# A change to a kernel

A Trainium2 kernel in raw Bass. Each change is traced through the code before it is run; then its result is given, and at the end why.

## The inputs

The reference program's inputs, by name, type and shape:

~~~text
L0_attn_x: float32 [8, 512, 256]
L0_attn_Wq: float32 [256, 256]
L0_attn_bq: float32 [256]
L0_attn_Wk: float32 [256, 256]
L0_attn_bk: float32 [256]
L0_attn_Wv: float32 [256, 256]
L0_attn_bv: float32 [256]
L0_attn_Wo: float32 [256, 256]
L0_attn_bo: float32 [256]
L0_attn_R: float32 [16, 16]
L0_ffn_wg: float32 [256, 8]
L0_ffn_w1: float32 [8, 256, 1024]
L0_ffn_b1: float32 [8, 1024]
L0_ffn_w2: float32 [8, 1024, 256]
L0_ffn_b2: float32 [8, 256]
~~~

## The kernel

This version passes the check below. Parts that the changes do not touch are left out, as marked.

~~~python
from contextlib import ExitStack
import concourse.bass as bass
from concourse import mybir
F32 = mybir.dt.float32
BF16 = mybir.dt.bfloat16
F16 = mybir.dt.float16
I32 = mybir.dt.int32
ALU = mybir.AluOpType
ACT = mybir.ActivationFunctionType
AX = mybir.AxisListType
P = 128
HEAD_DIM = 16
EPS_LN = 1e-5
EPS_Z = 1e-8
CAPACITY_FACTOR = 1.25
FAR = 1.0e6
C_GATE, C_ID, C_SHIFT, C_RSTD, EXTRA = 0, 1, 2, 3, 4
W_SCALE, H_SCALE = 64.0, 8.0
def macaron_kernel(nc, x, Wq, bq, Wk, bk, Wv, bv, Wo, bo, R, wg, w1, b1, w2, b2, out):
    NBAT, SEQ, D = x.shape
    E, _, F = w1.shape
    T = NBAT * SEQ
    KD = D // P
    NJ = SEQ // P
    FM = F // P
    CAP = int(CAPACITY_FACTOR * T / E)
    NS = CAP // P
    HALF = CAP // 2
    SLOTS = E * CAP
    ROW = D + EXTRA
    QSCALE = 1.0 / float(HEAD_DIM) ** 0.5
    GT, ID, SHIFT, RSTD = D + C_GATE, D + C_ID, D + C_SHIFT, D + C_RSTD
    x_rows = x.rearrange("b s d -> (b s) d")
    out_rows = out.rearrange("b s d -> (b s) d")
    x1_rows = nc.dram_tensor("x1_rows", [T, D], F32).ap()
    routed = [nc.dram_tensor(f"routed{i}", [SLOTS, ROW], F32).ap() for i in range(2)]
    after_ffn = [x1_rows, out_rows]
    with ExitStack() as ctx:
        def sb(name, shape, dt=F32):
            return ctx.enter_context(nc.sbuf_tensor(name, shape, dt))
        def sem(name):
            return ctx.enter_context(nc.semaphore(name))
        def sem2(name):
            return [sem(f"{name}_even"), sem(f"{name}_odd")]
# ... lines 45 to 98 left out
        xe = [sb(f"xe{i}", [P, NS, ROW]) for i in range(2)]
        xs = sb("xs", [P, NS, D])
        arena = sb("arena", [P, FM * CAP])
        def half_precision(words):
            halves = words.bitcast(F16)
            n = halves.shape[-1] // 2
            return [halves[:, i * n:(i + 1) * n] for i in range(2)]
# ... lines 106 to 116 left out
        x1 = [sb(f"x1_{i}", [P, NJ, D]) for i in range(2)]
# ... lines 118 to 125 left out
        def in_spare(block, n):
            return spare[:, block * SEQ:(block + n) * SEQ].rearrange("p (k t) -> p k t", k=n)
# ... lines 128 to 137 left out
        def in_rows(block):
            return spare_rows[:, block * NJ * D:(block + 1) * NJ * D]
# ... lines 140 to 143 left out
        NH = P // HEAD_DIM
# ... lines 145 to 147 left out
        ps = ctx.enter_context(nc.psum_tensor("ps", [P, 8, 512], F32))
        OUT_BANKS = [(2 + i, 3 * i, min(3, NJ * KD - 3 * i)) for i in range((NJ * KD + 2) // 3)]
        def tok_banks(b):
            return ps[:, b:b + 2, :].rearrange("p b (j d) -> p (b j) d", d=D)
# ... lines 152 to 191 left out
        s_rcnt = sem("s_rcnt")
        s_rpm = sem("s_rpm")
        s_rpos = sem("s_rpos")
        s_rslot = sem("s_rslot")
        s_rover = sem("s_rover")
        s_ridx = sem("s_ridx")
        s_rscat_first = sem("s_rscat_first")
        s_rscat = sem2("s_rscat")
        s_keep = sem2("s_keep")
        s_w1 = sem2("s_w1")
        s_w2 = sem2("s_w2")
        s_xe = sem2("s_xe")
        s_xs = sem("s_xs")
        s_yid = sem("s_yid")
        s_xtp = sem("s_xtp")
        s_xhi = sem("s_xhi")
        s_xlo = sem("s_xlo")
        s_w1hi = sem("s_w1hi")
        s_w1lo = sem("s_w1lo")
        s_w2hi = sem("s_w2hi")
        s_w2lo = sem("s_w2lo")
        s_h = sem("s_h")
        s_hf = sem("s_hf")
        s_hhi = sem("s_hhi")
        s_hlo = sem("s_hlo")
        s_y = sem("s_y")
        s_yb = sem("s_yb")
        s_yrow = sem("s_yrow")
        s_yscat = sem2("s_yscat")
        s_ax = sem2("s_ax")
        s_ast = sem("s_ast")
        s_avar = sem("s_avar")
        s_ave = sem("s_ave")
        s_ars = sem("s_ars")
        s_ash = sem("s_ash")
        s_axn = sem("s_axn")
        s_xb = sem("s_xb")
        s_atp = sem("s_atp")
        s_axhi = sem("s_axhi")
        s_axlo = sem("s_axlo")
        s_qkps = sem("s_qkps")
        s_qk = sem("s_qk")
        s_qk2 = sem("s_qk2")
# ... lines 235 to 242 left out
        s_kvps = sem("s_kvps")
        s_kv = sem("s_kv")
        s_ops = sem("s_ops")
        s_o = sem("s_o")
        s_otp = sem("s_otp")
        s_ohi = sem("s_ohi")
        s_olo = sem("s_olo")
        s_yps = sem("s_yps")
        s_aggr_go = sem("s_aggr_go")
        s_scatter_go = sem("s_scatter_go")
        s_split_go = sem("s_split_go")
        LOGITS, COUNTS = [3, 6], [2, 7]
        T_BANKS = [6, 7, 0]
        N_CONST = 13
        ALL_ROUTED = 16 * NJ * NBAT // 2
        ALL_SLOTS = 16 * NS * E // 2
        def steps(eng, first, loop_from, loop_to, last, body):
            for n in range(first, loop_from):
                body(n, n // 2, n)
            with eng.Fori(0, (loop_to - loop_from) // 2) as i:
                for u in range(2):
                    body(loop_from + u + 2 * i, (loop_from + u) // 2 + i, loop_from + u)
            for n in range(loop_to, last):
                body(n, n // 2, n)
        def route_rows(r):
            return rows_first[:, r, :, :] if r < NBAT else rows[r % 2]
        def route_xn(r):
            return xn_first[r % 4] if r < NBAT else r_xn[r % 2]
        def route_mv(r):
            return mv_first[:, r, :, :] if r < NBAT else r_mv[r % 2]
        def route_xT(r):
            return xT_first if r < NBAT and r % 2 == 0 else [r_xT_hi[:, :, :], r_xT_lo[:, :, :]]
        def route_bank(r):
            return 0 if r < NBAT and r % 2 == 0 else 4
        def route_idx(r):
            return idx_first[:, r, :] if r < NBAT else r_idx[r % 2]
        QK_ORDER = [1, 2, 0, 3]
        block = ctx.enter_context(nc.Block())
        @block.sync
        def _(sp):
            def load_rows(n):
                sp.dma_start(rows_first[:, n, :, 0:D],
                             x_rows[n * SEQ:(n + 1) * SEQ, :].rearrange("(j p) d -> p j d", p=P)
                             ).then_inc(s_rx[n], 16)
            def fill(ph):
                sp.dma_start(routed[ph].rearrange("(n p) d -> p n d", p=P),
                             filler[:, :, :].to_broadcast([P, SLOTS // P, ROW])).then_inc(s_fill[ph], 16)
            def load_weights(n, h, r):
                e = n - (r // E) * E
                if r >= 2:
                    sp.wait_ge(s_w1lo, KD * (n - 1))
                sp.dma_start(w1_sb[r % 2][:, :, :],
                             w1[bass.ds(e, 1), :, :].rearrange("e (k p) f -> p (e k) f", p=P)
                             ).then_inc(s_w1[r % 2], 16)
                if r >= 2:
                    sp.wait_ge(s_w2lo, 2 * (n - 1))
                sp.dma_start(w2_sb[r % 2][:, :, :],
                             w2[bass.ds(e, 1), :, :].rearrange("e (m p) d -> p (e m) d", p=P)
                             ).then_inc(s_w2[r % 2], 16)
            def load_slots(n, h, r):
                ph = r // E
                if r >= 2:
                    sp.wait_ge(s_yrow, NS * (n - 1))
                    sp.wait_ge(s_yid, n - 1)
                sp.dma_start(xe[r % 2][:, :, :],
                             routed[ph][bass.ds((n - ph * E) * CAP, CAP), :].rearrange("(s p) d -> p s d", p=P)
                             ).then_inc(s_xe[r % 2], 16)
            def load_both(n, h, r):
                load_weights(n, h, r)
                load_slots(n, h, r)
            load_rows(0)
            load_rows(1)
            for i, w in enumerate((Wq, Wk, Wv, Wo)):
                sp.dma_start(w_raw[:, i, :, :], w.rearrange("(m p) d -> p m d", p=P)).then_inc(s_wload, 16)
            sp.dma_start(bias_rows[0:E * FM, :], b1.rearrange("e (m p) -> (e m) p", p=P)).then_inc(s_wload, 16)
            for i, b in enumerate((bq, bk)):
                lo = E * FM + i * KD
                sp.dma_start(bias_rows[lo:lo + KD, :], b.rearrange("(m p) -> m p", p=P)).then_inc(s_wload, 16)
            sp.dma_start(wg_sb[:, :, :], wg.rearrange("(k p) e -> p k e", p=P)).then_inc(s_wg, 16)
            for n in range(2, NBAT):
                load_rows(n)
            sp.wait_ge(s_const, N_CONST)
            fill(0)
            load_weights(0, 0, 0)
            load_weights(1, 0, 1)
            sp.dma_start(bv_sb[:, 0, :], bv.rearrange("(a d) -> a d", a=1).to_broadcast([P, D])).then_inc(s_bload, 16)
            sp.dma_start(bo_sb[:, 0, :], bo.rearrange("(a d) -> a d", a=1).to_broadcast([P, D])).then_inc(s_bload, 16)
            sp.dma_start(b2_sb[:, :, :].rearrange("p e d -> p (e d)"),
                         b2.rearrange("(a e) d -> a (e d)", a=1).to_broadcast([P, E * D])).then_inc(s_bload, 16)
            sp.wait_ge(s_rzero, 1)
            for hd in range(P // HEAD_DIM):
                at = slice(hd * HEAD_DIM, (hd + 1) * HEAD_DIM)
                sp.dma_start(r_heads[at, at], R).then_inc(s_rload, 16)
            sp.wait_ge(s_rscat_first, 16 * NJ * NBAT)
            load_slots(0, 0, 0)
            load_slots(1, 0, 1)
            sp.dma_start(x1_rows, x_rows).then_inc(s_base, 16)
            fill(1)
            steps(sp, 2, 2, E, E, load_both)
            def load_x1(n, h, r):
                if r >= 2:
                    sp.wait_ge(s_axn, NJ * (n - 1))
                    sp.wait_ge(s_xb, n - 1)
                sp.dma_start(x1[r % 2][:, :, :],
                             x1_rows[bass.ds(n * SEQ, SEQ), :].rearrange("(j p) d -> p j d", p=P)
                             ).then_inc(s_ax[r % 2], 16)
            def store_x2(n, h, r):
                sp.wait_ge(s_x2, 2 * (n + 1))
                sp.dma_start(out_rows[bass.ds(n * SEQ, SEQ), :].rearrange("(j p) d -> p j d", p=P),
                             rows[r % 2][:, :, 0:D]).then_inc(s_keep[r % 2], 16)
            for q in s_yscat:
                sp.wait_ge(q, ALL_SLOTS)
            load_x1(0, 0, 0)
            load_x1(1, 0, 1)
            load_weights(E, E // 2, E)
            load_weights(E + 1, E // 2, E + 1)
            def attention_traffic(n, h, r):
                load_x1(n, h, r)
                store_x2(n - 2, h - 1, r - 2)
            steps(sp, 2, 2, NBAT, NBAT, attention_traffic)
            store_x2(NBAT - 2, NBAT // 2 - 1, NBAT - 2)
            store_x2(NBAT - 1, NBAT // 2 - 1, NBAT - 1)
            for q in s_rscat:
                sp.wait_ge(q, ALL_ROUTED)
            load_slots(E, E // 2, E)
            load_slots(E + 1, E // 2, E + 1)
            steps(sp, E + 2, E + 2, 2 * E, 2 * E, load_both)
            for q in s_keep:
                sp.wait_ge(q, 16 * NBAT // 2)
            for q in s_yscat:
                sp.wait_ge(q, 2 * ALL_SLOTS)
        @block.gpsimd
        def _(pool):
            pool.memset(filler[:, :, :], 0.0).then_inc(s_const, 1)
            pool.memset(ident[:, :], 0.0).then_inc(s_const, 1)
            pool.memset(ones[:, :], 1.0).then_inc(s_const, 1)
            pool.memset(ones_b[:, :], 1.0).then_inc(s_const, 1)
# ... lines 380 to 401 left out
            pool.tensor_copy(kv[:, :, P:P + NH],
                             same_head[:, :].rearrange("p (a h d) -> p a h d", a=1, d=HEAD_DIM)[:, :, :, 0]
                             .to_broadcast([P, KD, NH])).then_inc(s_const, 1)
            pool.tensor_scalar(minus_half_head[:, :], same_head[:, :], -0.5, None, ALU.mult).then_inc(s_const, 1)
            def route_rstd(n, h, r):
                at = route_mv(r)[:, :, 1:2]
                pool.wait_ge(s_rvar, n + 1)
                pool.tensor_tensor(at, at, eps[:, :, None], ALU.add).then_inc(s_rve, 1)
                pool.wait_ge(s_rve, n + 1)
                pool.tensor_tensor(route_rows(r)[:, :, RSTD:RSTD + 1], at, exponent[:, :, None],
                                   ALU.pow).then_inc(s_rrs, 1)
            def route_scatter(n, h, r):
                ph = r // NBAT
                pool.wait_ge(s_fill[ph], 16)
                pool.wait_ge(s_ridx, n + 1)
                pool.wait_ge(s_rgate, n + 1)
                if r >= NBAT:
                    pool.wait_ge(s_rid, n - NBAT + 1)
                else:
                    pool.wait_ge(s_rid_first, 1)
                pool.wait_ge(s_rsh, n + 1)
                pool.sem_inc(s_scatter_go, 1)
                for j in range(NJ):
                    landed = s_rscat_first if ph == 0 else s_rscat[r % 2]
                    pool.indirect_dma_start(routed[ph], bass.IndirectOffsetOnAxis(ap=route_idx(r)[:, j:j + 1], axis=0),
                                            route_rows(r)[:, j, :], None, bounds_check=SLOTS - 1,
                                            oob_is_err=False).then_inc(landed, 16)
            for n in range(NBAT):
                route_rstd(n, n // 2, n)
            for n in range(NBAT):
                route_scatter(n, n // 2, n)
            def w2_high(n, h, r):
                pool.wait_ge(s_w2[r % 2], 16 * (h + 1))
                if r >= 1:
                    pool.wait_ge(s_y, NS * n)
                pool.sem_inc(s_split_go, 1)
                for i in range(2):
                    nc.gpsimd.tensor_scalar(w2_hi[:, i * FM // 2:(i + 1) * FM // 2, :],
                                            w2_sb[r % 2][:, i * FM // 2:(i + 1) * FM // 2, :],
                                            W_SCALE, None, ALU.mult).then_inc(s_w2hi, 1)
            def slots_out(n, h, r):
                ph = r // E
                pool.wait_ge(s_yid, n + 1)
                for s in range(NS):
                    pool.wait_ge(s_yrow, NS * n + s + 1)
                    pool.sem_inc(s_scatter_go, 1)
                    pool.indirect_dma_start(after_ffn[ph],
                                            bass.IndirectOffsetOnAxis(ap=y_idx[r % 2][:, s:s + 1], axis=0),
                                            y_rows[r % 2][:, s, :], None, bounds_check=T - 1,
                                            oob_is_err=False).then_inc(s_yscat[r % 2], 16)
                if r % E != E - 1:
                    w2_high(n + 1, h if r % 2 == 0 else h + 1, r + 1)
            w2_high(0, 0, 0)
            pool.wait_ge(s_base, 16)
            steps(pool, 0, 0, E - 2, E, slots_out)
            def add_bo(n, h, r):
                pool.wait_ge(s_ax[r % 2], 16 * (h + 1))
                if r >= 2:
                    pool.wait_ge(s_x2, 2 * (n - 1))
                pool.tensor_tensor(xb[r % 2][:, :, :], x1[r % 2][:, :, :],
                                   bo_sb[:, :, :].to_broadcast([P, NJ, D]), ALU.add).then_inc(s_xb, 1)
            def norm_rstd(n, h, r):
                at = a_mv[:, :, 1:2]
                pool.wait_ge(s_avar, n + 1)
                pool.tensor_tensor(at, at, eps[:, :, None], ALU.add).then_inc(s_ave, 1)
                pool.wait_ge(s_ave, n + 1)
                if r >= 1:
                    pool.wait_ge(s_axn, NJ * n)
                pool.tensor_tensor(a_rs[:, :, 1:2], at, exponent[:, :, None], ALU.pow).then_inc(s_ars, 1)
            def attend(n, h, r):
                hb = h - 1 if r % 2 == 0 else h
                if r >= 2:
                    route_scatter(NBAT + n - 2, NBAT // 2 + h - 1, NBAT + r - 2)
                if r < NBAT - 1:
                    norm_rstd(n + 1, h, r + 1)
                if r < NBAT:
                    add_bo(n, h, r)
                if 1 <= r <= NBAT:
                    route_rstd(NBAT + n - 1, NBAT // 2 + hb, NBAT + r - 1)
# ... lines 481 to 488 left out
        def _(act):
# ... lines 490 to 495 left out
            nc.scalar.mul(qk_bias[:, :], ps[:, 4, E * FM:E * FM + 2 * KD], QSCALE).then_inc(s_wT, 1)
            def route_norm(n, h, r):
                at = route_rows(r)
                act.wait_ge(s_rsh, n + 1)
                if r >= NBAT + 2:
                    act.wait_ge(s_rtp, n - 1)
                elif 4 <= r < NBAT:
                    act.wait_ge(s_rtp, n - 3)
                for j in range(NJ):
                    nc.scalar.activation(route_xn(r)[:, j, :], at[:, j, 0:D], ACT.Identity,
                                               scale=at[:, j, RSTD:RSTD + 1], bias=at[:, j, SHIFT:SHIFT + 1]
                                               ).then_inc(s_rxn, 1)
            def route_evacuate(n, h, r):
                act.wait_ge(s_rtp, n + 1)
                if r >= NBAT:
                    act.wait_ge(s_rlg, n)
                elif r >= 2:
                    act.wait_ge(s_rlg, n - 1)
                for k in range(KD):
                    nc.scalar.copy(route_xT(r)[0][:, k, :], ps[:, route_bank(r) + k, :]).then_inc(s_rxhi, 1)
            def route_exp(n, h, r):
                act.wait_ge(s_rdl, n + 1)
                if r >= 1:
                    act.wait_ge(s_rsum, n)
                nc.scalar.activation(r_ex[:, :, :], r_dl[:, :, :], ACT.Exp,
                                     scale=1.0 / W_SCALE).then_inc(s_rex, 1)
            for n in range(4):
                route_norm(n, n // 2, n)
                if n == 1:
                    route_evacuate(0, 0, 0)
            for n in range(NBAT):
                if n + 1 < NBAT:
                    route_evacuate(n + 1, (n + 1) // 2, n + 1)
                if n + 4 < NBAT:
                    route_norm(n + 4, (n + 4) // 2, n + 4)
                route_exp(n, n // 2, n)
            def slots_T(n, h, r):
                for c in range((NS + 1) // 2):
                    w = min(2, NS - 2 * c) * P
                    act.wait_ge(s_xtp, 3 * n + c + 1)
                    nc.scalar.copy(xT_hi[:, :, 2 * c * P:2 * c * P + w],
                                   ps[:, T_BANKS[c], :].rearrange("p (k t) -> p k t", k=KD)[:, :, 0:w]
                                   ).then_inc(s_xhi, 1)
            def w1_high(n, h, r):
                act.wait_ge(s_w1[r % 2], 16 * (h + 1))
                if r >= 1:
                    act.wait_ge(s_h, FM * n)
                for k in range(KD):
                    nc.scalar.activation(w1_hi[:, k, :], w1_sb[r % 2][:, k, :], ACT.Copy,
                                         scale=W_SCALE).then_inc(s_w1hi, 1)
            def relu(n, h, r):
                if r >= 1:
                    act.wait_ge(s_y, NS * n)
                for m in range(FM):
                    act.wait_ge(s_h, FM * n + m + 1)
# ... lines 551 to 558 left out
            def expert(n, h, r):
                relu(n, h, r)
                if r % E != E - 1:
                    slots_T(n + 1, h, r + 1)
                    w1_high(n + 1, h if r % 2 == 0 else h + 1, r + 1)
# ... lines 564 to 566 left out
            def norm(n, h, r):
                act.wait_ge(s_ash, n + 1)
                if r >= 1:
                    act.wait_ge(s_atp, n)
                for j in range(NJ):
                    nc.scalar.activation(a_xn[:, j, :], x1[r % 2][:, j, :], ACT.Identity,
                                         scale=a_rs[:, j, 1:2], bias=a_rs[:, j, 0:1]).then_inc(s_axn, 1)
# ... lines 574 to 624 left out
        def _(pe):
# ... lines 626 to 638 left out
            def product(dst, pairs):
                for i, (stationary, moving) in enumerate(pairs):
                    mm = nc.tensor.matmul(dst, stationary, moving, start=(i == 0), stop=(i == len(pairs) - 1))
                return mm
            def rows_T(n, h, r):
                b = route_bank(r)
                if r > NBAT:
                    pe.wait_ge(s_rxlo, KD * n)
                elif 2 <= r < NBAT:
                    pe.wait_ge(s_rxlo, KD * (n - 1))
                for j in range(NJ):
                    pe.wait_ge(s_rxn, NJ * n + j + 1)
                    for k in range(KD):
                        mm = nc.tensor.transpose(ps[:, b + k, j * P:(j + 1) * P],
                                                 route_xn(r)[:, j, k * P:(k + 1) * P], ident[:, :])
                mm.then_inc(s_rtp, 1)
            def logits(n, h, r):
                pe.wait_ge(s_rxlo, KD * (n + 1))
                if r >= 1:
                    pe.wait_ge(s_rdl, n)
                    pe.wait_ge(s_req, n)
                x_hi, x_lo = route_xT(r)
                for j in range(NJ):
                    mm = product(ps[:, LOGITS[r // NBAT], j * E:(j + 1) * E],
                                 [(x[:, k, j * P:(j + 1) * P], w[:, k, :]) for k in range(KD)
                                  for x, w in ((x_hi, wg_hi), (x_hi, wg_lo), (x_lo, wg_hi), (x_lo, wg_lo))])
                mm.then_inc(s_rlg, 1)
            def counts(n, h, r):
                pe.wait_ge(s_roh, n + 1)
                if r % NBAT == 0:
                    pe.wait_ge(s_zero, r // NBAT + 1)
                else:
                    pe.wait_ge(s_rseen, n - r // NBAT)
                if r >= 1:
                    pe.wait_ge(s_rpm, n)
                oh = r_oh[r % 2]
                dst = ps[:, COUNTS[r // NBAT], 0:NJ * E].rearrange("p (j e) -> p j e", e=E)
                nc.tensor.matmul(dst, upto[:, :], oh[:, :, :], start=True, stop=False)
                nc.tensor.matmul(dst, ones_b[:, :], r_seen[r % 2][:, :, :].to_broadcast([P, NJ, E]),
                                 start=False, stop=False)
                for back in range(1, NJ):
                    mm = nc.tensor.matmul(dst[:, back:NJ, :], ones_b[:, :], oh[:, 0:NJ - back, :],
                                          start=False, stop=(back == NJ - 1))
                mm.then_inc(s_rcnt, 1)
            rows_T(0, 0, 0)
            for n in range(NBAT + 1):
                if n + 1 < NBAT:
                    rows_T(n + 1, (n + 1) // 2, n + 1)
                if n < NBAT:
                    logits(n, n // 2, n)
                if n >= 1:
                    counts(n - 1, (n - 1) // 2, n - 1)
            def slots_T(n, h, r):
                pe.wait_ge(s_xs, n + 1)
                for c in range((NS + 1) // 2):
                    if c == 2 and r % E:
                        pe.wait_ge(s_hf, FM * n - 1)
                    for s in range(2 * c, min(2 * c + 2, NS)):
                        for k in range(KD):
                            at = k * 2 * P + (s - 2 * c) * P
                            mm = nc.tensor.transpose(ps[:, T_BANKS[c], at:at + P],
                                                     xs[:, s, k * P:(k + 1) * P], ident[:, :])
                    mm.then_inc(s_xtp, 1)
            def hidden(n, h, r):
                pe.wait_ge(s_xlo, 3 * n + 3)
                pe.wait_ge(s_w1lo, KD * (n + 1))
                for m in range(FM):
                    if r >= 1 or m >= 2:
                        pe.wait_ge(s_hf, FM * n + m - 1)
                    b = 2 * (m % 2)
                    parts = [(w1_hi, xT_hi), (w1_hi, xT_lo), (w1_lo, xT_hi)]
                    for k in range(KD):
                        for i, (w_part, x_part) in enumerate(parts):
                            for a in range(2):
                                mm = nc.tensor.matmul(ps[:, b + a, 0:HALF], w_part[:, k, m * P:(m + 1) * P],
# ... lines 714 to 716 left out
            def expert_out(n, h, r):
                pe.wait_ge(s_hhi, FM * (n + 1))
                pe.wait_ge(s_w2lo, 2 * (n + 1))
                for s in range(NS):
                    if r >= 1 or s >= 2:
                        pe.wait_ge(s_yb, NS * n + s - 1)
                    b = 4 + s % 2 if r % 2 == 0 else 4 + (s + 1) % 2
                    for w_part in (w2_hi, w2_lo):
# ... lines 725 to 733 left out
            def expert(n, h, r):
                hidden(n, h, r)
                if r % E != E - 1:
                    slots_T(n + 1, h, r + 1)
                expert_out(n, h, r)
# ... lines 739 to 837 left out
        def _(dve):
# ... lines 839 to 841 left out
            nc.vector.tensor_copy(rows_first[:, :, :, ID].rearrange("p n j -> p n j"),
                                  ids[:, :].rearrange("p (n j) -> p n j", j=NJ)).then_inc(s_rid_first, 1)
            def route_stats(n, h, r):
                x_at = route_rows(r)
                if r < NBAT:
                    dve.wait_ge(s_rx[r], 16)
                for j in range(NJ):
                    if r >= NBAT:
                        dve.wait_ge(s_x2, 2 * (n - NBAT) + j // 2 + 1)
                    ins = nc.vector.bn_stats(r_st[r % 2][:, j, :], x_at[:, j, 0:D])
                ins.then_inc(s_rst, 1)
                if r >= NBAT:
                    nc.vector.tensor_copy(x_at[:, :, ID:ID + 1],
                                          ids[:, bass.ds((n - NBAT) * NJ, NJ)][:, :, None]).then_inc(s_rid, 1)
                dve.wait_ge(s_rst, n + 1)
                if r > NBAT:
                    dve.wait_ge(s_rrs, n)
                dve.sem_inc(s_aggr_go, 1)
                for j in range(NJ):
                    ins = nc.vector.bn_aggr(route_mv(r)[:, j, :], r_st[r % 2][:, j, :])
                ins.then_inc(s_rvar, 1)
            def route_low(n, h, r):
                hi, lo = route_xT(r)
                for k in range(KD):
                    dve.wait_ge(s_rxhi, KD * n + k + 1)
                    nc.vector.tensor_tensor(lo[:, k, :], ps[:, route_bank(r) + k, :], hi[:, k, :],
                                            ALU.subtract).then_inc(s_rxlo, 1)
            def route_shift(n, h, r):
                x_at = route_rows(r)
                dve.wait_ge(s_rrs, n + 1)
                nc.vector.scalar_tensor_tensor(out=x_at[:, :, SHIFT:SHIFT + 1], in0=route_mv(r)[:, :, 0:1],
                                               scalar=-1.0, in1=x_at[:, :, RSTD:RSTD + 1],
                                               op0=ALU.mult, op1=ALU.mult).then_inc(s_rsh, 1)
            def route_choose(n, h, r):
                lg = ps[:, LOGITS[r // NBAT], 0:NJ * E].rearrange("p (j e) -> p j e", e=E)
# ... lines 877 to 888 left out
                nc.vector.tensor_tensor(r_sc[:, :, :], r_eq[:, :, :], rank[:, None, :].to_broadcast(wide),
                                        ALU.mult).then_inc(s_rsc, 1)
                dve.wait_ge(s_rsc, n + 1)
                nc.vector.tensor_reduce(best[:, :], r_sc[:, :, :], AX.X, ALU.max).then_inc(s_rbest, 1)
# ... lines 893 to 897 left out
            def route_seen(n, h, r):
                oh, seen, nxt = r_oh[r % 2], r_seen[r % 2], r_seen[1 - r % 2]
                if r % NBAT == NBAT - 1:
                    return
                dve.wait_ge(s_roh, n + 1)
                with nc.allow_low_precision(reason="counts up to 4, exact in bfloat16"):
                    nc.vector.tensor_reduce(r_sumj[:, :], oh[:, :, :].rearrange("p j e -> p e j"), AX.X,
                                            ALU.add).then_inc(s_rsumj, 1)
                skipped = r // NBAT
                dve.wait_ge(s_rsumj, n + 1 - skipped)
                if r >= 1:
                    dve.wait_ge(s_rcnt, n)
                if r % NBAT == 0:
                    dve.wait_ge(s_zero, r // NBAT + 1)
                nc.vector.tensor_tensor(nxt[:, 0, :], seen[:, 0, :], r_sumj[:, :], ALU.add).then_inc(s_rseen, 1)
            def route_place(n, h, r):
                x_at = route_rows(r)
                dve.wait_ge(s_rex, n + 1)
                nc.vector.tensor_reduce(r_sum[:, :], r_ex[:, :, :], AX.X, ALU.add).then_inc(s_rsum, 1)
                dve.wait_ge(s_rsum, n + 1)
                nc.vector.reciprocal(r_inv[:, :], r_sum[:, :]).then_inc(s_rinv, 1)
                dve.wait_ge(s_rcnt, n + 1)
                nc.vector.tensor_tensor(r_pm[:, :, :], r_oh[r % 2][:, :, :],
                                        ps[:, COUNTS[r // NBAT], 0:NJ * E].rearrange("p (j e) -> p j e", e=E),
                                        ALU.mult).then_inc(s_rpm, 1)
                dve.wait_ge(s_rinv, n + 1)
                nc.vector.tensor_scalar(x_at[:, :, GT:GT + 1], r_inv[:, :, None], 0.5, None,
                                        ALU.mult).then_inc(s_rgate, 1)
                dve.wait_ge(s_rpm, n + 1)
                nc.vector.tensor_reduce(r_pos[:, :], r_pm[:, :, :], AX.X, ALU.add).then_inc(s_rpos, 1)
                dve.wait_ge(s_rpos, n + 1)
                nc.vector.scalar_tensor_tensor(out=r_slot[:, :], in0=r_best[r % 2][:, :], scalar=-float(CAP),
                                               in1=r_pos[:, :], op0=ALU.mult, op1=ALU.add).then_inc(s_rslot, 1)
                nc.vector.tensor_scalar(r_over[:, :], r_pos[:, :], float(CAP), FAR, ALU.is_gt,
                                        ALU.mult).then_inc(s_rover, 1)
                dve.wait_ge(s_rslot, n + 1)
                dve.wait_ge(s_rover, n + 1)
                nc.vector.scalar_tensor_tensor(out=route_idx(r)[:, :], in0=r_slot[:, :], scalar=float(SLOTS - 1),
                                               in1=r_over[:, :], op0=ALU.add, op1=ALU.add).then_inc(s_ridx, 1)
            def projections_low():
                for i in range(4):
                    dve.wait_ge(s_wT, i + 1)
                    nc.vector.scalar_tensor_tensor(out=wT_lo[:, i, :, :].rearrange("p k d -> p (k d)"),
                                                   in0=ps[:, i, :], scalar=W_SCALE,
                                                   in1=wT_hi[:, i, :, :].rearrange("p k d -> p (k d)"),
                                                   op0=ALU.mult, op1=ALU.subtract).then_inc(s_wTlo, 1)
                dve.wait_ge(s_wg, 16)
                nc.vector.tensor_scalar(wg_hi[:, :, :], wg_sb[:, :, :], W_SCALE, None, ALU.mult).then_inc(s_wghi, 1)
                dve.wait_ge(s_wghi, 1)
                nc.vector.scalar_tensor_tensor(out=wg_lo[:, :, :], in0=wg_sb[:, :, :], scalar=W_SCALE,
                                               in1=wg_hi[:, :, :], op0=ALU.mult, op1=ALU.subtract).then_inc(s_wglo, 1)
            for n in range(NBAT + 1):
                if n == 2:
                    projections_low()
                if n < NBAT:
                    route_stats(n, n // 2, n)
                if n >= 1:
                    route_shift(n - 1, (n - 1) // 2, n - 1)
            route_low(0, 0, 0)
            for n in range(NBAT + 1):
                if n + 1 < NBAT:
                    route_low(n + 1, (n + 1) // 2, n + 1)
                if n < NBAT:
                    route_choose(n, n // 2, n)
                    route_seen(n, n // 2, n)
                if n >= 1:
                    route_place(n - 1, (n - 1) // 2, n - 1)
            def slots_norm(n, h, r):
                at = xe[r % 2]
                dve.wait_ge(s_xe[r % 2], 16 * (h + 1))
                if r >= 1:
                    dve.wait_ge(s_xtp, 3 * n)
                for s in range(NS):
                    ins = nc.vector.tensor_scalar(xs[:, s, :], at[:, s, 0:D], at[:, s, RSTD:RSTD + 1],
                                                  at[:, s, SHIFT:SHIFT + 1], ALU.mult, ALU.add)
                ins.then_inc(s_xs, 1)
                if r >= 2:
                    dve.wait_ge(s_yscat[r % 2], 16 * NS * h)
                nc.vector.tensor_copy(y_idx[r % 2][:, :, None], at[:, :, ID:ID + 1]).then_inc(s_yid, 1)
            def w1_low(n, h, r):
                for k in range(KD):
                    dve.wait_ge(s_w1hi, KD * n + k + 1)
                    nc.vector.scalar_tensor_tensor(out=w1_lo[:, k, :], in0=w1_sb[r % 2][:, k, :], scalar=W_SCALE,
                                                   in1=w1_hi[:, k, :], op0=ALU.mult,
                                                   op1=ALU.subtract).then_inc(s_w1lo, 1)
            def w2_low(n, h, r, i):
                at = slice(i * FM // 2, (i + 1) * FM // 2)
                dve.wait_ge(s_w2hi, 2 * n + i + 1)
                nc.vector.scalar_tensor_tensor(out=w2_lo[:, at, :], in0=w2_sb[r % 2][:, at, :], scalar=W_SCALE,
                                               in1=w2_hi[:, at, :], op0=ALU.mult,
                                               op1=ALU.subtract).then_inc(s_w2lo, 1)
            def slots_T_low(n, h, r):
                for c in range((NS + 1) // 2):
                    w = min(2, NS - 2 * c) * P
                    dve.wait_ge(s_xhi, 3 * n + c + 1)
                    nc.vector.tensor_tensor(xT_lo[:, :, 2 * c * P:2 * c * P + w],
                                            ps[:, T_BANKS[c], :].rearrange("p (k t) -> p k t", k=KD)[:, :, 0:w],
                                            xT_hi[:, :, 2 * c * P:2 * c * P + w], ALU.subtract).then_inc(s_xlo, 1)
            def h_low(n, h, r, m):
                dve.wait_ge(s_hf, FM * n + m + 1)
                nc.vector.tensor_tensor(hT_lo[:, m, :], h_full[:, m % 2, :], hT_hi[:, m, :],
                                        ALU.subtract).then_inc(s_hlo, 1)
            def slots_add(n, h, r):
                at = xe[r % 2]
                for s in range(NS):
                    q = s % 2 if r % 2 == 0 else (s + 1) % 2
                    dve.wait_ge(s_y, NS * n + s + 1)
                    if r >= 1 or s >= 2:
                        dve.wait_ge(s_yrow, NS * n + s - 1)
                    nc.vector.scalar_tensor_tensor(out=y_b[:, q, :], in0=ps[:, 4 + q, 0:D],
                                                   scalar=1.0 / (H_SCALE * W_SCALE),
                                                   in1=b2_sb[:, bass.ds(n - (r // E) * E, 1), :].rearrange(
                                                       "p e d -> p (e d)"),
                                                   op0=ALU.mult, op1=ALU.add).then_inc(s_yb, 1)
                    dve.wait_ge(s_yb, NS * n + s + 1)
                    nc.vector.scalar_tensor_tensor(out=y_rows[r % 2][:, s, :], in0=y_b[:, q, :],
                                                   scalar=at[:, s, GT:GT + 1], in1=at[:, s, 0:D],
                                                   op0=ALU.mult, op1=ALU.add).then_inc(s_yrow, 1)
            def expert(n, h, r):
                hn = h if r % 2 == 0 else h + 1
                for m in range(FM):
                    h_low(n, h, r, m)
                    if m in (FM // 2 - 1, FM // 2 + 1):
                        w2_low(n, h, r, (m - FM // 2 + 1) // 2)
                    if m == FM // 2 and r % E != E - 1:
                        slots_norm(n + 1, hn, r + 1)
                if r % E != E - 1:
                    slots_T_low(n + 1, hn, r + 1)
                    w1_low(n + 1, hn, r + 1)
                slots_add(n, h, r)
            dve.wait_ge(s_bload, 48)
            w1_low(0, 0, 0)
            slots_norm(0, 0, 0)
            slots_T_low(0, 0, 0)
            steps(dve, 0, 2, E - 2, E, expert)
            def norm_stats(n, h, r):
                dve.wait_ge(s_ax[r % 2], 16 * (h + 1))
                for j in range(NJ):
                    ins = nc.vector.bn_stats(a_st[:, j, :], x1[r % 2][:, j, :])
                ins.then_inc(s_ast, 1)
                dve.wait_ge(s_ast, n + 1)
                dve.sem_inc(s_aggr_go, 1)
                for j in range(NJ):
                    ins = nc.vector.bn_aggr(a_mv[:, j, :], a_st[:, j, :])
                ins.then_inc(s_avar, 1)
            def norm_shift(n, h, r):
                dve.wait_ge(s_ars, n + 1)
                if r >= 1:
                    dve.wait_ge(s_axn, NJ * n)
                nc.vector.scalar_tensor_tensor(out=a_rs[:, :, 0:1], in0=a_mv[:, :, 0:1], scalar=-1.0,
                                               in1=a_rs[:, :, 1:2], op0=ALU.mult, op1=ALU.mult).then_inc(s_ash, 1)
            def attend(n, h, r):
                early, late, placed = r < NBAT, 1 <= r <= NBAT, r >= 2
                b, rb = n - 1, r - 1
                hb = h - 1 if r % 2 == 0 else h
                hn = h if r % 2 == 0 else h + 1
                if r < NBAT - 1:
                    norm_stats(n + 1, hn, r + 1)
                if late:
# ... lines 1057 to 1059 left out
                    nc.vector.tensor_tensor(kv[:, :, 0:P], ps[:, 2, 0:D].rearrange("p (m e) -> p m e", e=P),
                                            same_head[:, None, :].to_broadcast([P, KD, P]),
                                            ALU.mult).then_inc(s_kv, 1)
                if early:
                    for k in range(KD):
# ... lines 1065 to 1070 left out
                if late:
                    def out_blocks(bank, blocks):
                        return ps[:, bank, 0:blocks * (P + NH)].rearrange("p (g c) -> p g c", c=P + NH)
                    dve.wait_ge(s_ops, b + 1)
                    for bank, first, blocks in OUT_BANKS:
                        nc.vector.tensor_scalar(zt[:, first:first + blocks, :], out_blocks(bank, blocks)[:, :, P:P + NH],
                                                EPS_Z, None, ALU.add).then_inc(s_zt, 1)
                    dve.wait_ge(s_zt, len(OUT_BANKS) * (b + 1))
                    nc.vector.reciprocal(zr[:, :, :], zt[:, :, :]).then_inc(s_z, 1)
# ... lines 1080 to 1082 left out
                    for bank, first, blocks in OUT_BANKS:
                        ins = nc.vector.tensor_tensor(
# ... lines 1085 to 1087 left out
                            zr[:, first:first + blocks, :, None].to_broadcast([P, blocks, NH, HEAD_DIM]), ALU.mult)
                    ins.then_inc(s_o, 1)
                if placed:
                    route_place(NBAT + n - 2, h, NBAT + r - 2)
                if early:
                    for i, c in enumerate(QK_ORDER):
# ... lines 1094 to 1096 left out
                        nc.vector.tensor_scalar(qk[:, c, :], ps[:, 4 + c, :], QSCALE / W_SCALE, qk_bias[:, c:c + 1],
                                                ALU.mult, ALU.add).then_inc(s_qk, 1)
                if late:
                    for k in range(KD):
# ... lines 1101 to 1103 left out
                if early:
# ... lines 1105 to 1107 left out
                    nc.vector.scalar_tensor_tensor(out=vt[r % 2][:, :, :], in0=tok_banks(2), scalar=1.0 / W_SCALE,
                                                   in1=bv_sb[:, :, :].to_broadcast([P, NJ, D]),
                                                   op0=ALU.mult, op1=ALU.add).then_inc(s_v, 1)
                if r < NBAT - 1:
                    norm_shift(n + 1, hn, r + 1)
                if late:
# ... lines 1114 to 1117 left out
                    for i in range(2):
                        at = slice(2 * i, 2 * i + 2)
                        dve.wait_ge(s_yps, 2 * b + i + 1)
                        nc.vector.scalar_tensor_tensor(out=rows[rb % 2][:, at, 0:D], in0=tok_banks(0)[:, at, :],
                                                       scalar=1.0 / W_SCALE, in1=xb[rb % 2][:, at, :],
                                                       op0=ALU.mult, op1=ALU.add).then_inc(s_x2, 1)
                    route_stats(NBAT + b, NBAT // 2 + hb, NBAT + rb)
                    route_shift(NBAT + b, NBAT // 2 + hb, NBAT + rb)
# ... lines 1126 to 1137 left out
_INS = ["L0_attn_x", "L0_attn_Wq", "L0_attn_bq", "L0_attn_Wk", "L0_attn_bk", "L0_attn_Wv", "L0_attn_bv",
        "L0_attn_Wo", "L0_attn_bo", "L0_attn_R", "L0_ffn_wg", "L0_ffn_w1", "L0_ffn_b1", "L0_ffn_w2", "L0_ffn_b2"]
_OUTS = [((8, 512, 256), "float32")]
def kernel(**inputs):
# ... lines 1142 to 1147 left out
    for name in _INS:
        a = _np.ascontiguousarray(inputs[name])
        arrays[f"in_{name}_dram"] = a
        args.append(nc.dram_tensor(f"in_{name}_dram", a.shape, _mybir.dt.from_np(a.dtype), kind="ExternalInput").ap())
    for i, (shape, dtype) in enumerate(_OUTS):
        dt = _mybir.dt.from_np(_np.dtype(dtype))
        args.append(nc.dram_tensor(f"out_{i}_dram", shape, dt, kind="ExternalOutput").ap())
# ... lines 1155 to 1159 left out
~~~

## The check

Each version is built for the chip and then run in the instruction-level simulator with its race detector on. The run must end, and the outputs must be finite and agree with the reference within bounds. A version can fail by a data race, a semaphore race, a deadlock, NaN or inf, wrong values, a read of memory that it has not written, or a refusal by the build. The simulator fills memory that was never written with NaN and refuses most reads of bytes that still belong to an earlier tile. The race detector takes semaphore waits and drains, with what follows from them, as order. Queue order serves between TensorE's matmuls and transposes, except in the row-tile case below; on another engine it does not order a compute instruction's write after an earlier compute instruction's read, whatever the distance. It also counts as data races, when nothing orders them, two engines on one PSUM bank and 32-partition quadrant, reads included; two matmuls from different row tiles of one tiling mode into one bank and quadrant; and two Pool instructions in which different Q7 cores both read or both write the same 16 partitions, the cores being counted from each operand's start partition. A wait on an engine's compute instruction covers its earlier compute instructions. Most reads of SBUF or PSUM bytes last written under another tensor's name are refused, padding included.

## Change 1, to the kernel above

~~~diff
--- before.py
+++ after.py
@@ -201,6 +201,7 @@
         s_w1 = sem2("s_w1")
         s_w2 = sem2("s_w2")
         s_xe = sem2("s_xe")
+        s_xe_first = [sem(f"s_xe_first{i}") for i in range(2)]
         s_xs = sem("s_xs")
         s_yid = sem("s_yid")
         s_xtp = sem("s_xtp")
@@ -219,6 +220,7 @@
         s_yrow = sem("s_yrow")
         s_yscat = sem2("s_yscat")
         s_ax = sem2("s_ax")
+        s_ax_first = [sem(f"s_ax_first{i}") for i in range(2)]
         s_ast = sem("s_ast")
         s_avar = sem("s_avar")
         s_ave = sem("s_ave")
@@ -252,6 +254,9 @@
         s_scatter_go = sem("s_scatter_go")
         s_split_go = sem("s_split_go")
         LOGITS, COUNTS = [3, 6], [2, 7]
+        SLOT_PIECES = [(0, 2), (2, NS)]
+        ROW_PIECES = [(0, NJ // 2), (NJ // 2, NJ)]
+        AHEAD = 5
         T_BANKS = [6, 7, 0]
         N_CONST = 13
         ALL_ROUTED = 16 * NJ * NBAT // 2
@@ -307,6 +312,11 @@
                 sp.dma_start(xe[r % 2][:, :, :],
                              routed[ph][bass.ds((n - ph * E) * CAP, CAP), :].rearrange("(s p) d -> p s d", p=P)
                              ).then_inc(s_xe[r % 2], 16)
+            def load_first_slots(ph):
+                for i, (lo, hi) in enumerate(SLOT_PIECES):
+                    sp.dma_start(xe[0][:, lo:hi, :],
+                                 routed[ph][lo * P:hi * P, :].rearrange("(s p) d -> p s d", p=P)
+                                 ).then_inc(s_xe_first[i], 16)
             def load_both(n, h, r):
                 load_weights(n, h, r)
                 load_slots(n, h, r)
@@ -319,10 +329,12 @@
                 lo = E * FM + i * KD
                 sp.dma_start(bias_rows[lo:lo + KD, :], b.rearrange("(m p) -> m p", p=P)).then_inc(s_wload, 16)
             sp.dma_start(wg_sb[:, :, :], wg.rearrange("(k p) e -> p k e", p=P)).then_inc(s_wg, 16)
-            for n in range(2, NBAT):
+            for n in range(2, AHEAD):
                 load_rows(n)
             sp.wait_ge(s_const, N_CONST)
             fill(0)
+            for n in range(AHEAD, NBAT):
+                load_rows(n)
             load_weights(0, 0, 0)
             load_weights(1, 0, 1)
             sp.dma_start(bv_sb[:, 0, :], bv.rearrange("(a d) -> a d", a=1).to_broadcast([P, D])).then_inc(s_bload, 16)
@@ -334,7 +346,7 @@
                 at = slice(hd * HEAD_DIM, (hd + 1) * HEAD_DIM)
                 sp.dma_start(r_heads[at, at], R).then_inc(s_rload, 16)
             sp.wait_ge(s_rscat_first, 16 * NJ * NBAT)
-            load_slots(0, 0, 0)
+            load_first_slots(0)
             load_slots(1, 0, 1)
             sp.dma_start(x1_rows, x_rows).then_inc(s_base, 16)
             fill(1)
@@ -352,7 +364,10 @@
                              rows[r % 2][:, :, 0:D]).then_inc(s_keep[r % 2], 16)
             for q in s_yscat:
                 sp.wait_ge(q, ALL_SLOTS)
-            load_x1(0, 0, 0)
+            for i, (lo, hi) in enumerate(ROW_PIECES):
+                sp.dma_start(x1[0][:, lo:hi, :],
+                             x1_rows[lo * P:hi * P, :].rearrange("(j p) d -> p j d", p=P)
+                             ).then_inc(s_ax_first[i], 16)
             load_x1(1, 0, 1)
             load_weights(E, E // 2, E)
             load_weights(E + 1, E // 2, E + 1)
@@ -364,7 +379,9 @@
             store_x2(NBAT - 1, NBAT // 2 - 1, NBAT - 1)
             for q in s_rscat:
                 sp.wait_ge(q, ALL_ROUTED)
-            load_slots(E, E // 2, E)
+            sp.wait_ge(s_yrow, NS * (E - 1))
+            sp.wait_ge(s_yid, E - 1)
+            load_first_slots(1)
             load_slots(E + 1, E // 2, E + 1)
             steps(sp, E + 2, E + 2, 2 * E, 2 * E, load_both)
             for q in s_keep:
@@ -426,10 +443,12 @@
                     pool.indirect_dma_start(routed[ph], bass.IndirectOffsetOnAxis(ap=route_idx(r)[:, j:j + 1], axis=0),
                                             route_rows(r)[:, j, :], None, bounds_check=SLOTS - 1,
                                             oob_is_err=False).then_inc(landed, 16)
-            for n in range(NBAT):
+            for n in range(AHEAD):
                 route_rstd(n, n // 2, n)
             for n in range(NBAT):
                 route_scatter(n, n // 2, n)
+                if n + AHEAD < NBAT:
+                    route_rstd(n + AHEAD, (n + AHEAD) // 2, n + AHEAD)
             def w2_high(n, h, r):
                 pool.wait_ge(s_w2[r % 2], 16 * (h + 1))
                 if r >= 1:
@@ -455,7 +474,11 @@
             pool.wait_ge(s_base, 16)
             steps(pool, 0, 0, E - 2, E, slots_out)
             def add_bo(n, h, r):
-                pool.wait_ge(s_ax[r % 2], 16 * (h + 1))
+                if r == 0:
+                    for q in s_ax_first:
+                        pool.wait_ge(q, 16)
+                else:
+                    pool.wait_ge(s_ax[r % 2], 16 * (h + r % 2))
                 if r >= 2:
                     pool.wait_ge(s_x2, 2 * (n - 1))
                 pool.tensor_tensor(xb[r % 2][:, :, :], x1[r % 2][:, :, :],
@@ -519,16 +542,16 @@
                     act.wait_ge(s_rsum, n)
                 nc.scalar.activation(r_ex[:, :, :], r_dl[:, :, :], ACT.Exp,
                                      scale=1.0 / W_SCALE).then_inc(s_rex, 1)
-            for n in range(4):
+            for n in range(3):
                 route_norm(n, n // 2, n)
                 if n == 1:
                     route_evacuate(0, 0, 0)
             for n in range(NBAT):
                 if n + 1 < NBAT:
                     route_evacuate(n + 1, (n + 1) // 2, n + 1)
-                if n + 4 < NBAT:
-                    route_norm(n + 4, (n + 4) // 2, n + 4)
                 route_exp(n, n // 2, n)
+                if n + 3 < NBAT:
+                    route_norm(n + 3, (n + 3) // 2, n + 3)
             def slots_T(n, h, r):
                 for c in range((NS + 1) // 2):
                     w = min(2, NS - 2 * c) * P
@@ -689,11 +712,11 @@
                 if n >= 1:
                     counts(n - 1, (n - 1) // 2, n - 1)
             def slots_T(n, h, r):
-                pe.wait_ge(s_xs, n + 1)
                 for c in range((NS + 1) // 2):
                     if c == 2 and r % E:
                         pe.wait_ge(s_hf, FM * n - 1)
                     for s in range(2 * c, min(2 * c + 2, NS)):
+                        pe.wait_ge(s_xs, NS * n + s + 1)
                         for k in range(KD):
                             at = k * 2 * P + (s - 2 * c) * P
                             mm = nc.tensor.transpose(ps[:, T_BANKS[c], at:at + P],
@@ -946,10 +969,10 @@
                 dve.wait_ge(s_wghi, 1)
                 nc.vector.scalar_tensor_tensor(out=wg_lo[:, :, :], in0=wg_sb[:, :, :], scalar=W_SCALE,
                                                in1=wg_hi[:, :, :], op0=ALU.mult, op1=ALU.subtract).then_inc(s_wglo, 1)
-            for n in range(NBAT + 1):
+            for n in range(AHEAD + 1):
                 if n == 2:
                     projections_low()
-                if n < NBAT:
+                if n < AHEAD:
                     route_stats(n, n // 2, n)
                 if n >= 1:
                     route_shift(n - 1, (n - 1) // 2, n - 1)
@@ -962,15 +985,23 @@
                     route_seen(n, n // 2, n)
                 if n >= 1:
                     route_place(n - 1, (n - 1) // 2, n - 1)
+                if 1 <= n <= NBAT - AHEAD:
+                    route_stats(n + AHEAD - 1, (n + AHEAD - 1) // 2, n + AHEAD - 1)
+                if 2 <= n <= NBAT - AHEAD + 1:
+                    route_shift(n + AHEAD - 2, (n + AHEAD - 2) // 2, n + AHEAD - 2)
             def slots_norm(n, h, r):
                 at = xe[r % 2]
-                dve.wait_ge(s_xe[r % 2], 16 * (h + 1))
+                ph = r // E
+                if r % E:
+                    dve.wait_ge(s_xe[r % 2], 16 * (h + 1 if r % 2 else h - ph))
                 if r >= 1:
                     dve.wait_ge(s_xtp, 3 * n)
                 for s in range(NS):
-                    ins = nc.vector.tensor_scalar(xs[:, s, :], at[:, s, 0:D], at[:, s, RSTD:RSTD + 1],
-                                                  at[:, s, SHIFT:SHIFT + 1], ALU.mult, ALU.add)
-                ins.then_inc(s_xs, 1)
+                    for i, (lo, hi) in enumerate(SLOT_PIECES):
+                        if r % E == 0 and s == lo:
+                            dve.wait_ge(s_xe_first[i], 16 * (ph + 1))
+                    nc.vector.tensor_scalar(xs[:, s, :], at[:, s, 0:D], at[:, s, RSTD:RSTD + 1],
+                                            at[:, s, SHIFT:SHIFT + 1], ALU.mult, ALU.add).then_inc(s_xs, 1)
                 if r >= 2:
                     dve.wait_ge(s_yscat[r % 2], 16 * NS * h)
                 nc.vector.tensor_copy(y_idx[r % 2][:, :, None], at[:, :, ID:ID + 1]).then_inc(s_yid, 1)
@@ -1031,8 +1062,11 @@
             slots_T_low(0, 0, 0)
             steps(dve, 0, 2, E - 2, E, expert)
             def norm_stats(n, h, r):
-                dve.wait_ge(s_ax[r % 2], 16 * (h + 1))
+                if r >= 1:
+                    dve.wait_ge(s_ax[r % 2], 16 * (h + r % 2))
                 for j in range(NJ):
+                    if r == 0 and j % (NJ // 2) == 0:
+                        dve.wait_ge(s_ax_first[j // (NJ // 2)], 16)
                     ins = nc.vector.bn_stats(a_st[:, j, :], x1[r % 2][:, j, :])
                 ins.then_inc(s_ast, 1)
                 dve.wait_ge(s_ast, n + 1)
~~~

### Trace

1. Hunks in order.
 - Four semaphores: `s_xe_first[0..1]`, `s_ax_first[0..1]`.
 - Constants: `SLOT_PIECES`, `ROW_PIECES`, `AHEAD = 5`.
 - SP: `load_first_slots` loads `xe[0]` in two pieces.
 - SP: row loads 5..7 move behind `fill(0)`.
 - SP: `x1[0]` comes in two pieces, and `load_slots(E)` becomes two waits plus `load_first_slots(1)`.
 - Pool: `route_rstd` 5..7 are interleaved with scatters, and `add_bo` gets new waits.
 - ACT: three norms run ahead instead of four, and the norm follows `route_exp`.
 - PE: `slots_T` waits for `s_xs` per slot.
 - DVE: stats and shifts 5..7 move into the routing loop, `slots_norm` increments `s_xs` per slot with new `xe` waits, and `norm_stats` gets new waits.

2. Sizes. The output is (8, 512, 256), so NBAT=8, SEQ=512, D=256, T=4096, KD=2, NJ=4. `T_BANKS` has three entries and `s_xtp` counts 3 per expert, so NS is 5 or 6. CAP=1.25·4096/E with E=8 gives 640 and NS=5. The pieces are then slots 0-1 and 2-4, and row pieces 0-1 and 2-3. Both pairs cover their tile without overlap. Source rows `lo * P:hi * P` are 0..255 and 256..639, matching `[P, 2, ROW]` and `[P, 3, ROW]`.

3. Do the `s_xe[0]` counts still match? Loads that increment it are n=2,4,6 and then 10,12,14, since n=0 and n=8 go to `s_xe_first`. The wait is `16 * (h - ph)`. At n=2, h=1, it waits for 16; at n=6, h=3, for 48; at n=10, h=5, ph=1, for 64, the fourth increment; at n=14 for 96, the sixth. The odd side keeps `h + 1`: at n=9, h=4, that is 80, the fifth load. The DVE loop in phase 0 has r=2,3, so `slots_norm` sees r=3,4. No looped trace stands for r=0. The phase-1 DVE driver is among the left-out lines; `r % E != E - 1` in `expert` means slots E must be normed by a separate call there.

4. Can two DMAs in flight share a semaphore? The Trainium skill's DMA page warns that early engine increments of a later DMA can satisfy a wait meant for an earlier one. The two pieces use separate semaphores. Second use of `s_xe_first`: `load_first_slots(1)` follows `sp.wait_ge(q, ALL_SLOTS)` on both `s_yscat`, which follow the phase-0 DVE work that waited for 16. On `s_xe[0]`, load n=4 needs `s_yrow` ≥ 15, so expert 2 has consumed its load. This use is ordered.

5. Is `xe[0]` free at load E? The old call with n=8 waited for `s_yrow` ≥ NS·7 = 35 and `s_yid` ≥ 7. The new lines have `NS * (E - 1)` and `E - 1`, the same numbers. Expert 6 is the last reader of `xe[0]`, and its `slots_add` finishes at `s_yrow` = 35. Its normalizing reads precede `s_yid` = 7.

6. `slots_norm` at r=0: s=0 matches lo=0 and waits on piece 0; s=2 matches lo=2 and waits on piece 1; the ID copy over all slots comes later. In phase 1 both waits are for 32. Every read is behind its own piece.

7. `s_xs` now counts 5 per expert. The visible waiter is PE: `NS * n + s + 1`. Expert 0: 1..5; expert 3: 16..20; expert 15: 76..80. One engine increments it in queue order. The old wait for the whole expert also guarded banks 6, 7, 0. Does the first of five increments guard as much? Before slots_T(0), the readers of bank 0 are DVE `route_low(6)` and the ACT evacuation it waits for through `s_rxhi`; both precede the first `tensor_scalar` in DVE order. Before slots_T(E), `route_place` and `route_choose` on banks 7 and 6 and the `tok_banks(0)` read are DVE instructions issued earlier. Between experts, `hidden` waits for `s_xlo` ≥ 3n+3, so the previous transposed banks have been read. Overwriting `xs` still waits for `s_xtp` ≥ 3n, and nothing earlier in the queue is skipped.

8. `s_ax[0]`: increments at n=2,4,6. The waits are `16 * (h + r % 2)`: n=2 gives 16, n=6 gives 48; odd n=1 gives 16, n=7 gives 64. For r=0 Pool waits for both pieces before `tensor_tensor` over all of `x1[0]`; DVE waits for piece 0 at j=0 and piece 1 at j=2. ACT `norm(0)` is behind `s_ash`, hence behind both. The refill of `x1[0]` at n=2 waits for `s_axn` ≥ 4 and `s_xb` ≥ 1. The Pool driver of `attend` is left out; the `r >= 2` guards on reuse only fit a loop that begins at r ≥ 2.

9. DVE routing order. Preloop n=0..5: stats 0..4, shifts 0..4. Pool gives `s_rrs` 1..5 first, so shift(4) is met. Main loop: n=1 ends with stats(5); n=2 with stats(6), shift(5); n=3 with stats(7), shift(6); n=4 with shift(7). All eight appear once and in order, so `s_rst`, `s_rvar`, `s_rsh` keep meaning batch n.

10. Reuse of `r_st`: stats(5) writes `r_st[1]`, read by the aggregation of batch 3. Queue order alone would not order that write. Stats(4) ran `dve.wait_ge(s_rst, 5)` on an instruction later than that aggregation, and that wait covers it. Stats(6) is covered by the wait for 6 in stats(5), and stats(8) by the wait for 8. `mv_first[:, r]` is distinct per batch.

11. Does DVE against Pool deadlock? shift(5) needs `s_rrs` ≥ 6 from rstd(5), behind scatter(0). Scatter(0) needs `s_ridx` ≥ 1, `s_rgate` ≥ 1 and `s_rsh` ≥ 1; place(0) is in DVE trip 1, before. Rstd(5) also needs `s_rvar` ≥ 6 from stats(5), in trip 1. shift(6) needs rstd(6), behind scatter(1), which needs place(1) in trip 2; shift(7) needs place(2), trip 3. `s_fill[0]` is raised by SP, whose wait on `s_const` is met by constants set up before Pool's routing. No cycle here.

12. ACT and PE. ACT: norm 0, 1, evacuate 0, norm 2; trip 0: evacuate 1, exp 0, norm 3. Evacuate 1 needs rows_T(1), which needs norm 1. exp(0) needs `s_rdl` ≥ 1 from choose(0), fed by logits(0), which comes before rows_T(2) on PE. Trip 1: evacuate 2 needs rows_T(2), norm 2 done; exp(1) needs `s_rsum` ≥ 1 from place(0), whose `s_rex` ≥ 1 is exp(0). Trip 2: rows_T(3) needs norm 3, done in trip 0; exp(2) needs choose(2) and `s_rsum` 2; then norm(5) waits for `s_rsh` ≥ 6. DVE reaches shift(5) after place(1), which needs exp(1) and counts(1); PE reaches counts(1) after rows_T(3) and logits(2), all available.

13. Middle and last trips: in trip 3 norm(6) needs shift(6), after place(2), whose exp(2) is past and whose counts(2) follows rows_T(4) with norm(4) from trip 1. In trip 4 norm(7) needs shift(7), after place(3), which needs exp(3) and counts(3); counts(3) follows rows_T(5), norm(5) from trip 2. Trip 7: exp(7) with no norm. Reuse of `xn_first[r % 4]` keeps `s_rtp` ≥ n-3. The lag of three norms is exactly enough. Parts of `route_choose` are left out; its new neighbours use none of its visible buffers.

14. Row loads 5..7 after `fill(0)`: each has its own `s_rx[n]`, waited for in `route_stats`; the scatter of n follows `s_rsh`, hence the load. Four more semaphores stand against the 256 on the core, of which some are reserved; the printed set is below that. New DMA operands are ordinary slices.

15. Weighing: every count and each cross-engine ring closed. The riskiest new access is stats(5) rewriting `r_st[1]` late, closed by `dve.wait_ge(s_rst, n + 1)` in stats(4); next is the DVE-Pool ring, closed by `place` preceding `shift` in each trip. What remains is the left-out drivers. The forecast is a pass.

Verdict before the run: it passes the check (chance of passing: 88 in 100).

### Result

The version passed the check.

## Why change 1 passed

A near version deadlocked:

~~~text
DeadlockException: Deadlock detected!
simulate(): machine quiescent with 12 timeline(s) still parked — deadlock:
  Core 0: DVE waits for ACT, ACT waits for DVE.
  The program has branches, so an instruction said to be still to come may never run.
  Core 0: DVE is stuck at I-6837 (TensorTensor, kernel.py:890): s_rxhi (Sem133) is 6 and must be >= 7. ACT I-1119 (TensorCopy, kernel.py:538) would add 1, but comes 8 instructions after I-1109, where ACT is stuck; 21 more instructions would add to it.
[cut]
~~~

From that version to this one:

~~~diff
--- before.py
+++ after.py
@@ -543,5 +543,5 @@
                 nc.scalar.activation(r_ex[:, :, :], r_dl[:, :, :], ACT.Exp,
                                      scale=1.0 / W_SCALE).then_inc(s_rex, 1)
-            for n in range(4):
+            for n in range(3):
                 route_norm(n, n // 2, n)
                 if n == 1:
@@ -550,7 +550,7 @@
                 if n + 1 < NBAT:
                     route_evacuate(n + 1, (n + 1) // 2, n + 1)
-                if n + 4 < NBAT:
-                    route_norm(n + 4, (n + 4) // 2, n + 4)
                 route_exp(n, n // 2, n)
+                if n + 3 < NBAT:
+                    route_norm(n + 3, (n + 3) // 2, n + 3)
             def slots_T(n, h, r):
                 for c in range((NS + 1) // 2):
~~~

The easiest place to break is the ring between ACT and DVE once `route_shift` for batches 5 to 7 moves into the DVE routing loop. `route_shift(5)` then ends DVE trip 2, and that trip begins with `route_low(3)`, which waits for `s_rxhi` ≥ `KD * 3 + 1` = 7. Only `route_evacuate(3)`, in ACT trip 2, raises it past 6.

The near version issued `route_norm(n + 4, ...)`, so `route_norm(5)` stood in ACT trip 1. It waits for `s_rsh` ≥ 6, which only `route_shift(5)` gives, and `route_evacuate(3)` stood behind it. The message prints DVE's side: `s_rxhi` is 6 and must be 7, with the increment 8 instructions behind ACT's stuck I-1109. That I-1109 belongs to `route_norm(5)` is likely, since its wait is not printed.

Here `route_norm(n + 3, ...)` puts `route_norm(5)` in ACT trip 2, after `route_evacuate(3)` and `route_exp(2)`. DVE can pass `route_low(3)`, do `route_place(1)`, whose `route_exp(1)` is done, and reach `route_shift(5)`. By the code, moving the norm behind `route_exp` while keeping the distance of four would still block `route_evacuate(3)` (not run). The deciding rule comes from the code: each engine's queue stops at an unmet wait. The message confirms the cycle.

On a chip. No chip run of this version is shown, and a pass in the simulator leaves that open.

The trace in hindsight. The forecast was right. Steps 12 and 13 decided it: they follow `route_norm(5)`, `(6)` and `(7)` to the shifts that feed them and find each in a reachable DVE trip. Step 12 is incomplete: it follows `evacuate 2` but not `route_evacuate(3)` and `route_low(3)`, the link on which the near version stopped, and step 15 ranks `r_st` and the DVE-Pool ring as riskier. "The lag of three norms is exactly enough" holds as an upper limit: a lag of four deadlocked. Steps 3, 8 and 13 touched left-out drivers and parts of `route_choose`; the pass settles those doubts for the simulator only.

To carry over. When producer work is moved later into an interleaved loop, recompute how far ahead each other engine's queue waits for it, and check which increments, such as `s_rxhi` here, stand behind that wait and are needed earlier in the producer's own trip.
